# A change to a kernel

A Trainium2 kernel in raw Bass for eight cores. Each change is traced through the code before it is run; then its result is given, and at the end why.

## The inputs

From the reference program:

~~~python
kernel_name = 'mk_macaron_d1_jaxref_1024_54a90f'
def setup_inputs(seed: int = 0):
    np.random.seed(seed)
    _w = jnp.asarray
    def _L0_attn_setup():
        import jax, jax.numpy as jnp
        import numpy as np
        D_IN = 1024
        D_ATT = 1024
        D_OUT = 1024
        N, S = (8, 4096)
        key = jax.random.key(seed)
        ks = jax.random.split(key, 5)
        sc_in = 1.0 / np.sqrt(D_IN)
        sc_att = 1.0 / np.sqrt(D_ATT)
        return {'x': jax.random.normal(ks[0], (N, S, D_IN), dtype=jnp.float32), 'Wq': jax.random.normal(ks[1], (D_IN, D_ATT), dtype=jnp.float32) * sc_in, 'bq': jnp.zeros((D_ATT,), dtype=jnp.float32), 'Wk': jax.random.normal(ks[2], (D_IN, D_ATT), dtype=jnp.float32) * sc_in, 'bk': jnp.zeros((D_ATT,), dtype=jnp.float32), 'Wv': jax.random.normal(ks[3], (D_IN, D_ATT), dtype=jnp.float32) * sc_in, 'bv': jnp.zeros((D_ATT,), dtype=jnp.float32), 'Wo': jax.random.normal(ks[4], (D_ATT, D_OUT), dtype=jnp.float32) * sc_att, 'bo': jnp.zeros((D_OUT,), dtype=jnp.float32)}
    _L0_attn_in = _L0_attn_setup()
    def _L0_ffn_setup():
        import jax, jax.numpy as jnp
        import numpy as np
        D_MODEL = 1024
        key = jax.random.key(seed)
        k_x, k_w, k_a1, k_a2 = jax.random.split(key, 4)
        x = jax.random.normal(k_x, (4, 2048, D_MODEL), dtype=jnp.float32)
        weight = jax.random.normal(k_w, (D_MODEL, D_MODEL), dtype=jnp.float32) * 0.02
        aux_weight1 = jax.random.normal(k_a1, (D_MODEL, D_MODEL), dtype=jnp.float32) * 0.02
        aux_weight2 = jax.random.normal(k_a2, (D_MODEL, D_MODEL), dtype=jnp.float32) * 0.02
        bias = jnp.zeros((D_MODEL,), dtype=jnp.float32)
        return {'x': x, 'weight': weight, 'aux_weight1': aux_weight1, 'aux_weight2': aux_weight2, 'bias': bias}
    _L0_ffn_in = _L0_ffn_setup()
    _d = {
        "L0_attn_x": _L0_attn_in["x"],
        "L0_attn_Wq": _L0_attn_in["Wq"],
        "L0_attn_bq": _L0_attn_in["bq"],
        "L0_attn_Wk": _L0_attn_in["Wk"],
        "L0_attn_bk": _L0_attn_in["bk"],
        "L0_attn_Wv": _L0_attn_in["Wv"],
        "L0_attn_bv": _L0_attn_in["bv"],
        "L0_attn_Wo": _L0_attn_in["Wo"],
        "L0_attn_bo": _L0_attn_in["bo"],
        "L0_ffn_weight": _L0_ffn_in["weight"],
        "L0_ffn_aux_weight1": _L0_ffn_in["aux_weight1"],
        "L0_ffn_aux_weight2": _L0_ffn_in["aux_weight2"],
        "L0_ffn_bias": _L0_ffn_in["bias"],
    }
    _x0 = _d["L0_attn_x"]
    _d["L0_attn_x"] = jax.random.normal(jax.random.fold_in(jax.random.key(seed), 1), (32, 2048, 1024), dtype=_x0.dtype)
    del _x0
    return _d
~~~

## The kernel

This version passes the check below. Parts that the changes do not touch are left out, as marked.

~~~python
import numpy as np
import concourse.bass as bass
import concourse.mybir as mybir
from concourse.bass_utils import run_bass_kernel_spmd
F32 = mybir.dt.float32
BF16 = mybir.dt.bfloat16
AF = mybir.ActivationFunctionType
ALU = mybir.AluOpType
AX = mybir.AxisListType
NCORES = 8
SEQ_PER_CORE = 4
S_LEN = 2048
D = 1024
TILE = 512
NT = SEQ_PER_CORE * S_LEN // TILE
NB = 4 * NT
TPS = S_LEN // TILE
NCH = D // 128
NPE = 6
def build_program():
    nc = bass.Bass("TRN2", target_bir_lowering=False)
    x_d = nc.dram_tensor("x", [SEQ_PER_CORE * S_LEN, D], F32, kind="ExternalInput").ap()
    wt_d = nc.dram_tensor("Wt", [D, D], F32, kind="ExternalInput").ap()
    a1_d = nc.dram_tensor("A1", [D, D], F32, kind="ExternalInput").ap()
    a2_d = nc.dram_tensor("A2", [D, D], F32, kind="ExternalInput").ap()
    wq_d = nc.dram_tensor("Wq", [D, D], F32, kind="ExternalInput").ap()
    wk_d = nc.dram_tensor("Wk", [D, D], F32, kind="ExternalInput").ap()
    wv_d = nc.dram_tensor("Wv", [D, D], F32, kind="ExternalInput").ap()
    wo_d = nc.dram_tensor("Wo", [D, D], F32, kind="ExternalInput").ap()
    bcol_d = {n: nc.dram_tensor(n, [128, NCH], F32, kind="ExternalInput").ap() for n in ("bq", "bk", "bv")}
    brow_d = {n: nc.dram_tensor(n, [D], F32, kind="ExternalInput").ap() for n in ("bo", "bfn")}
    ibf_d = nc.dram_tensor("Ibf", [128, 128], BF16, kind="ExternalInput").ap()
    out_d = nc.dram_tensor("out", [SEQ_PER_CORE * S_LEN, D], F32, kind="ExternalOutput").ap()
    y1sp = nc.dram_tensor("y1sp", [NT, 128, 4 * D], F32, kind="Internal").ap()
    u2sp = nc.dram_tensor("u2sp", [NT, 128, 4 * D], BF16, kind="Internal").ap()
    def sb(name, cols, dt=F32):
        return nc.alloc_sbuf_tensor(name, [128, cols], dt).ap()
    Mb = sb("Mb", NCH * D, BF16)
    W1 = sb("W1", NCH * D, BF16)
    W2 = sb("W2", NCH * D, BF16)
    W3 = sb("W3", NCH * D, BF16)
    XR = [sb(f"xr{i}", 4 * D) for i in range(3)]
    BF, BO = sb("BF", D), sb("BO", D)
    Tr = [sb(f"tr{i}", D) for i in range(4)]
    U = [sb(f"u{i}", D, BF16) for i in range(4)]
    UF = [sb(f"uf{i}", D, BF16) for i in range(4)]
    U2F = [sb(f"u2f{i}", 4 * D, BF16) for i in range(2)]
    ER = [sb(f"er{i}", TILE) for i in range(4)]
    RR = [sb(f"rr{i}", TILE) for i in range(4)]
    W4 = sb("W4", NCH * D, BF16)
    ibf = sb("ibf", 128, BF16)
    bcol = {n: sb(n + "_s", NCH) for n in ("bq", "bk", "bv")}
    KsumP, KVP = sb("KsumP", NCH * NT), sb("KVP", NCH * NT)
    Ksum, KV = sb("Ksum", NCH * SEQ_PER_CORE), sb("KV", NCH * SEQ_PER_CORE)
# ... lines 55 to 58 left out
    nb = [sb(f"nb{i}", 1) for i in range(4)]
    c_mhalf, c_eps6 = sb("c_mhalf", 1), sb("c_eps6", 1)
    Ab = [W1[:, 4 * D * i: 4 * D * i + 4 * D] for i in range(2)]
    Tf = [W2.bitcast(F32)[:, D * i: D * i + D] for i in range(4)]
    PP = [nc.alloc_psum_tensor(f"pp{i}", [128, D], F32).ap() for i in range(4)]
    HB = [PP[i // 2][:, 512 * (i % 2): 512 * (i % 2) + 512] for i in range(8)]
    psT = [HB[6 + i].bitcast(BF16) for i in range(2)]
    sem = nc.alloc_semaphore
    s_ibf, s_bcol, s_bf, s_bo = sem("s_ibf"), sem("s_bcol"), sem("s_bf"), sem("s_bo")
    s_w1 = [[sem(f"s_w1_{h}_{c}") for c in range(NCH)] for h in range(3)]
    s_a2 = [sem(f"s_a2_{c}") for c in range(NCH)]
    s_wk, s_wv, s_wq, s_wo = sem("s_wk"), sem("s_wv"), sem("s_wq"), sem("s_wo")
    s_x = [sem(f"s_x{i}") for i in range(3)]
    s_y1st = [sem(f"s_y1st{i}") for i in range(3)]
    s_u2st = [sem(f"s_u2st{i}") for i in range(2)]
    s_y1ld = [sem(f"s_y1ld{i}") for i in range(3)]
    s_u2ld = [sem(f"s_u2ld{i}") for i in range(2)]
    s_out = [sem(f"s_out{i}") for i in range(3)]
    s_u1t = [sem(f"s_u1t{i}") for i in range(4)]
    s_u2t = [sem(f"s_u2t{i}") for i in range(4)]
    s_u3t = [sem(f"s_u3t{i}") for i in range(4)]
    p_pt, p_m, p_t1, p_f1, p_k, p_v = (sem(n) for n in ("p_pt", "p_m", "p_t1", "p_f1", "p_k", "p_v"))
    p_q, p_o, p_f2 = (sem(n) for n in ("p_q", "p_o", "p_f2"))
    a_nb = sem("a_nb")
    a_pt, a_m, a_t1, a_th1, a_n2, a_kr = (sem(n) for n in ("a_pt", "a_m", "a_t1", "a_th1", "a_n2", "a_kr"))
    a_q, a_ln, a_w, a_g, a_th2 = (sem(n) for n in ("a_q", "a_ln", "a_w", "a_g", "a_th2"))
    v_pt, v_m = sem("v_pt"), sem("v_m")
    v_const, v_s1, v_n1, v_b1, v_y1, v_s2, v_kv, v_sum = (
        sem(n) for n in ("v_const", "v_s1", "v_n1", "v_b1", "v_y1", "v_s2", "v_kv", "v_sum"))
    v_qf, v_V, v_bo, v_y2, v_s3, v_bf, v_out = (
        sem(n) for n in ("v_qf", "v_V", "v_bo", "v_y2", "v_s3", "v_bf", "v_out"))
    g_r1, g_r2, g_n3 = sem("g_r1"), sem("g_r2"), sem("g_n3")
    def yslot(k):
        return (k + 1) % 3
    OPAIR = [PP[3], PP[2], PP[1], PP[3]]
    def qbank(k, c):
        return HB[(0, 1, 6, 7, 2, 3, 4, 5)[c] if k == 0 else (1, 4, 6, 2, 4, 7, 1, 6)[c]]
    def fpair(k, q):
        return PP[(0, 1, 1, 0)[q] if k + 1 < NT else q]
    def U1BUF(b):
        return U[b] if b < 4 else U[b % 2]
# ... lines 100 to 103 left out
    def kbank(c):
        return PP[1 + c % 2][:, 0:512]
    def vbank(c):
        return PP[1 + c % 2][:, 512:1024]
    def sync_program(s):
# ... lines 109 to 121 left out
        load_x(1)
        s.wait_ge(s_wv, 16)
        load_x(2)
        s.dma_start(out=BO, in_=brow_d["bo"].partition_broadcast(128)).then_inc(s_bo, 16)
        for k in range(NT):
            s.wait_ge(v_y1, 4 * (k + 1))
            s.dma_start(out=y1sp[k], in_=XR[k % 3]).then_inc(s_y1st[k % 3], 16)
            for q in range(4):
                s.wait_ge(s_u2t[q], 16 * (k + 1))
            s.dma_start(out=u2sp[k], in_=U2F[k % 2]).then_inc(s_u2st[k % 2], 16)
            if k + 3 < NT:
                s.wait_ge(s_y1st[k % 3], 16 * (k // 3 + 1))
                s.wait_ge(a_n2, 4 * (k + 1))
                load_x(k + 3)
        def load_y1(k):
            s.dma_start(out=XR[yslot(k)], in_=y1sp[k]).then_inc(s_y1ld[yslot(k)], 16)
        def load_u2(k):
            s.dma_start(out=U2F[k % 2], in_=u2sp[k]).then_inc(s_u2ld[k % 2], 16)
        for i in range(3):
            s.wait_ge(s_y1st[i], 16 * ((NT + 2 - i) // 3))
        for i in range(2):
            s.wait_ge(s_u2st[i], 16 * (NT // 2))
        s.wait_ge(a_n2, NB)
        load_y1(0)
        load_y1(1)
        s.wait_ge(p_v, 8 * (NT - 1))
        load_u2(0)
        s.wait_ge(p_v, 8 * NT)
        load_u2(1)
        for k in range(NT + 1):
            if k + 2 < NT:
                s.wait_ge(p_q, 8 * (k + 1))
                load_u2(k + 2)
            if k >= 1:
                for sb_ in range(4):
                    b = 4 * (k - 1) + sb_
                    s.wait_ge(v_out, b + 1)
                    s.dma_start(out=out_d[128 * b:128 * b + 128, :],
                                in_=XR[yslot(k - 1)][:, D * sb_: D * sb_ + D]).then_inc(s_out[yslot(k - 1)], 16)
            if k + 2 < NT:
                if k >= 1:
                    s.wait_ge(s_out[yslot(k - 1)], 64 * ((k - 1) // 3 + 1))
                load_y1(k + 2)
        for i in range(3):
            s.wait_ge(s_out[yslot(i)], 64 * ((NT + 2 - i) // 3))
    def gpsimd_program(g):
        def load_chunk(dst, src, c, done, lo=0, hi=D):
            g.dma_start(out=dst[:, D * c + lo: D * c + hi], in_=src[128 * c: 128 * c + 128, lo:hi]).then_inc(done, 16)
# ... lines 170 to 237 left out
    def tensor_program(t):
# ... lines 239 to 261 left out
        for c in range(NCH):
            t.wait_ge(s_a2[c], 16)
            for m in range(4):
# ... lines 265 to 268 left out
                    ins = m_matmul(m, h, c, HB[2 * m + h])
                if c == NCH - 1:
                    ins.then_inc(p_m, 1)
        def block_matmul(pair, lhs, lcols, rhs):
            for h in range(2):
                for c in range(NCH):
                    ins = t.matmul(out=pair[:, 512 * h: 512 * h + 512], lhsT=lhs[:, lcols(c): lcols(c) + 128],
                                   rhs=rhs[:, D * c + 512 * h: D * c + 512 * h + 512],
                                   start=(c == 0), stop=(c == NCH - 1))
            return ins
        def chunk_matmul(bank, w, c, fm):
            for d in range(NCH):
                ins = t.matmul(out=bank, lhsT=w[:, D * d + 128 * c: D * d + 128 * c + 128],
                               rhs=fm[:, TILE * d: TILE * d + TILE], start=(d == 0), stop=(d == NCH - 1))
            return ins
        def ffn1(b):
            if b >= NPE + 2:
                t.wait_ge(v_b1, b - 1)
# ... lines 287 to 307 left out
        def k_chunk(k, c):
            if c == 0:
                for q in range(4):
                    t.wait_ge(s_u2t[q], 16 * (k + 1))
            n = 8 * k + c
            if n >= 2:
                t.wait_ge(a_kr, n - 1)
            else:
                t.wait_ge(v_b1, 4 + n)
            chunk_matmul(kbank(c), W1, c, U2F[k % 2]).then_inc(p_k, 1)
        def v_chunk(k, c):
            n = 8 * k + c
            if n >= 2:
                t.wait_ge(v_kv, n - 1)
            chunk_matmul(vbank(c), W2, c, U2F[k % 2]).then_inc(p_v, 1)
# ... lines 323 to 357 left out
        u1_transpose(5)
        for b in range(3, NPE):
            ffn1(b)
        t.wait_ge(s_wk, 16)
        for j in range(NB):
            k, q = j // 4, j % 4
            k_chunk(k, 2 * q)
            if j == 0:
                t.wait_ge(s_wv, 16)
            v_chunk(k, 2 * q)
            if j + 6 < NB:
                ffn1(j + 6)
            k_chunk(k, 2 * q + 1)
            v_chunk(k, 2 * q + 1)
        t.wait_ge(s_wq, 16 * NCH)
        def q_chunk(k, c):
            if c == 0:
                t.wait_ge(s_u2ld[k % 2], 16 * (k // 2 + 1))
            if k >= 1:
                if c == 0:
                    if k == 1:
                        t.wait_ge(a_q, 2)
                    else:
                        t.wait_ge(v_bf, 4 * (k - 1))
                elif c == 1:
                    t.wait_ge(v_bo, 4 * (k - 1) + 2)
                elif c in (2, 5):
                    t.wait_ge(v_bo, 4 * k)
                elif c == 3:
                    t.wait_ge(v_bo, 4 * (k - 1) + 3)
                elif c == 4:
                    t.wait_ge(a_q, 8 * k + 2)
                elif c == 6:
                    t.wait_ge(v_bf, 4 * (k - 1) + 1)
                else:
                    t.wait_ge(a_q, 8 * k + 3)
            elif c < 4:
                t.wait_ge(v_b1, NB)
            elif c == 4:
                t.wait_ge(a_kr, 8 * NT - 1)
            elif c == 5:
                t.wait_ge(v_kv, 8 * NT - 1)
            elif c == 6:
                t.wait_ge(a_kr, 8 * NT)
            else:
                t.wait_ge(v_kv, 8 * NT)
            chunk_matmul(qbank(k, c), W3, c, U2F[k % 2]).then_inc(p_q, 1)
        def o_block(k, q):
            if q == 0:
                if k == 0:
                    t.wait_ge(s_wo, 16 * NCH)
                t.wait_ge(a_q, 8 * k + (4 if k == 0 else 8))
            elif q == 1:
                t.wait_ge(a_q, 8 * k + (8 if k == 0 else 5))
                if k >= 1:
                    t.wait_ge(v_bo, 4 * (k - 1) + 2)
            elif q == 2:
                if k == 0:
                    t.wait_ge(a_q, 6)
                else:
                    t.wait_ge(v_bf, 4 * (k - 1) + 3)
            else:
                t.wait_ge(v_bo, 4 * k + 1)
            for h in range(2):
                for c in range(NCH):
                    if q == 0 and h == 0:
                        t.wait_ge(v_V, 8 * k + c + 1)
                    ins = t.matmul(out=OPAIR[q][:, 512 * h: 512 * h + 512],
                                   lhsT=Ab[k % 2][:, TILE * c + 128 * q: TILE * c + 128 * q + 128],
                                   rhs=W4[:, D * c + 512 * h: D * c + 512 * h + 512],
                                   start=(c == 0), stop=(c == NCH - 1))
            ins.then_inc(p_o, 1)
        def ffn2(k, q):
            b = 4 * k + q
            if q == 0:
                if k >= 1:
                    t.wait_ge(v_bf, 4 * k)
                if k + 1 < NT:
                    t.wait_ge(a_q, 8 * (k + 1) + 1)
            elif k + 1 == NT:
                t.wait_ge(v_bo, 4 * k + (3, 2, 4)[q - 1])
            elif q == 1:
                t.wait_ge(a_q, 8 * (k + 1) + 4)
            elif q == 2:
                t.wait_ge(v_bf, b)
            else:
                t.wait_ge(a_q, 8 * (k + 1) + 7)
            t.wait_ge(s_u3t[q], 16 * (k + 1))
            block_matmul(fpair(k, q), UF[b % 4], lambda c: 128 * c, Mb).then_inc(p_f2, 1)
        for k in range(NT):
            q_chunk(k, 0)
            q_chunk(k, 1)
            q_chunk(k, 2)
            if k >= 1:
                ffn2(k - 1, 0)
            q_chunk(k, 3)
            q_chunk(k, 4)
            q_chunk(k, 5)
            q_chunk(k, 6)
            if k >= 1:
                ffn2(k - 1, 1)
            q_chunk(k, 7)
            if k >= 1:
                ffn2(k - 1, 2)
                ffn2(k - 1, 3)
            o_block(k, 0)
            o_block(k, 1)
            o_block(k, 2)
# ... lines 466 to 468 left out
    def scalar_program(a):
# ... lines 470 to 474 left out
        def u1_turn(b):
            a.wait_ge(v_n1, b + 1)
            a.wait_ge(p_f1, b - 3)
            a.dma_start(out=UF[b % 4].rearrange("p (c t) -> p c t", t=128), in_=U1BUF(b),
                        transpose=True).then_inc(s_u1t[b % 4], 16)
# ... lines 480 to 482 left out
        def m_out(m):
            a.wait_ge(p_m, m + 1)
            a.activation(out=Mb[:, D * m: D * m + D], in_=PP[(m - 4) % 3], func=AF.Copy).then_inc(a_m, 1)
# ... lines 486 to 490 left out
        def tanh1(b):
            a.wait_ge(v_b1, b + 1)
            a.activation(out=Tr[b % 4], in_=Tr[b % 4], func=AF.Tanh).then_inc(a_th1, 1)
        def norm2(b):
            a.wait_ge(g_r2, b + 1)
            if b >= 2:
                a.wait_ge(s_u2t[(b - 2) % 4], 16 * ((b - 2) // 4 + 1))
            else:
                a.wait_ge(p_t1, b + 3)
            a.activation(out=nb[b % 4], in_=rs[2][b % 4][:, 2:3], func=AF.Copy,
                         scale=rs[2][b % 4][:, 1:2]).then_inc(a_nb, 1)
            a.wait_ge(a_nb, b + 1)
            a.activation(out=U[2 + b % 2], in_=XR[(b // 4) % 3][:, D * (b % 4): D * (b % 4) + D], func=AF.Identity,
                         bias=nb[b % 4], scale=rs[2][b % 4][:, 1:2]).then_inc(a_n2, 1)
        def u2_turn(b):
            k = b // 4
            a.wait_ge(a_n2, b + 1)
            if k >= 2 and b % 4 == 0:
                a.wait_ge(p_v, 8 * (k - 1))
                a.wait_ge(s_u2st[k % 2], 16 * (k // 2))
            fm = U2F[k % 2].rearrange("p (c t) -> p c t", t=TILE)
            a.dma_start(out=fm[:, :, 128 * (b % 4): 128 * (b % 4) + 128], in_=U[2 + b % 2],
                        transpose=True).then_inc(s_u2t[b % 4], 16)
        def k_out(k, c):
            n = 8 * k + c
            a.wait_ge(p_k, n + 1)
            if n >= 4:
                a.wait_ge(v_kv, n - 3)
            a.activation(out=ER[n % 4], in_=kbank(c), func=AF.Exp, bias=bcol["bk"][:, c:c + 1], scale=1.0)
            a.activation(out=RR[n % 4], in_=kbank(c), func=AF.Relu, bias=bcol["bk"][:, c:c + 1],
                         scale=1.0).then_inc(a_kr, 1)
        m_out(4)
        m_out(5)
# ... lines 524 to 546 left out
        u1_turn(7)
        norm2(4)
        u2_turn(4)
        a.wait_ge(s_bcol, 48)
        for j in range(NB):
            k, q = j // 4, j % 4
            k_out(k, 2 * q)
            if j + 8 < NB:
                u1_turn(j + 8)
            if j + 5 < NB:
                norm2(j + 5)
            if j + 6 < NB:
                tanh1(j + 6)
            k_out(k, 2 * q + 1)
            if j + 5 < NB:
                u2_turn(j + 5)
        a.wait_ge(v_sum, SEQ_PER_CORE)
        def q_out(k, c):
            n = 8 * k + c
            a.wait_ge(p_q, n + 1)
            if n >= 4:
                a.wait_ge(v_V, n - 3)
            else:
                a.wait_ge(v_kv, 8 * NT)
            a.activation(out=ER[n % 4], in_=qbank(k, c), func=AF.Exp, bias=bcol["bq"][:, c:c + 1], scale=1.0)
            a.activation(out=RR[n % 4], in_=qbank(k, c), func=AF.Relu, bias=bcol["bq"][:, c:c + 1],
                         scale=1.0).then_inc(a_q, 1)
        def den_ln(k, c):
            n = 8 * k + c
            i = NCH * (k // TPS) + c
            a.wait_ge(v_qf, n + 1)
            a.activation(out=RR[n % 4], in_=ER[n % 4], func=AF.Ln, bias=c_eps6,
                         scale=Ksum[:, i:i + 1]).then_inc(a_ln, 1)
        def den_inv(k, c):
            n = 8 * k + c
            a.wait_ge(a_ln, n + 1)
            a.activation(out=RR[n % 4], in_=RR[n % 4], func=AF.Exp, scale=-1.0).then_inc(a_w, 1)
        def gelu(k, q):
            b = 4 * k + q
            a.wait_ge(v_bo, b + 1)
            a.activation(out=Tr[b % 4], in_=Tr[b % 4], func=AF.Gelu_apprx_tanh).then_inc(a_g, 1)
        def tanh2(k, q):
            b = 4 * k + q
            a.wait_ge(v_bf, b + 1)
            a.activation(out=Tf[q], in_=Tf[q], func=AF.Tanh).then_inc(a_th2, 1)
        def u3_turn(b):
            a.wait_ge(g_n3, b + 1)
            a.wait_ge(p_f1, NB)
            if b >= 4:
                a.wait_ge(p_f2, b - 3)
            a.dma_start(out=UF[b % 4].rearrange("p (c t) -> p c t", t=128), in_=U[b % 4],
                        transpose=True).then_inc(s_u3t[b % 4], 16)
        for k in range(NT):
            q_out(k, 0)
            q_out(k, 1)
            den_ln(k, 0)
# ... lines 603 to 628 left out
            den_inv(k, 7)
            if k >= 1:
                tanh2(k - 1, 0)
            gelu(k, 0)
            if k >= 1:
                tanh2(k - 1, 1)
                tanh2(k - 1, 2)
                tanh2(k - 1, 3)
            gelu(k, 1)
            gelu(k, 2)
            u3_turn(4 * k + 0)
            gelu(k, 3)
        for q in range(1, 4):
            u3_turn(4 * (NT - 1) + q)
        for q in range(4):
            tanh2(NT - 1, q)
    def vector_program(v):
        v.memset(c_mhalf, -0.5)
        v.memset(c_eps6, 1e-6).then_inc(v_const, 1)
        for h in range(2):
            for m in range(1, NCH, 2):
                v.wait_ge(p_pt, 8 * h + m + 1)
                v.tensor_copy(out=W4[:, D * m + 512 * h: D * m + 512 * h + 512], in_=HB[m]).then_inc(v_pt, 1)
        def moments(rows, w, m):
            v.bn_stats(out=w[:, 0:6], in_=rows[:, 0:512])
# ... lines 654 to 658 left out
        def yrows(b):
            return XR[yslot(b // 4)][:, D * (b % 4): D * (b % 4) + D]
        def stats1(b):
            if b % 4 == 0:
                v.wait_ge(s_x[(b // 4) % 3], 16 * (b // 12 + 1))
            v.wait_ge(v_s1, b)
            moments(xrows(b), bst[0], mv[1][b % 4])
            v.drain()
            v.tensor_scalar(out=rs[1][b % 4][:, 0:1], in0=mv[1][b % 4][:, 1:2], scalar1=1e-5, scalar2=None,
                            op0=ALU.add).then_inc(v_s1, 1)
        def norm1(b):
            v.wait_ge(g_r1, b + 1)
            if b >= NPE + 2:
                v.wait_ge(s_u1t[(b - 2) % 4], turned1(b - 2))
            elif b >= 6:
                v.wait_ge(p_t1, b - 1)
            elif b >= 4:
                v.wait_ge(p_t1, b - 3)
            v.tensor_scalar(out=U1BUF(b), in0=xrows(b), scalar1=mv[1][b % 4][:, 0:1], scalar2=rs[1][b % 4][:, 1:2],
                            op0=ALU.subtract, op1=ALU.mult).then_inc(v_n1, 1)
        def bias1(b):
            v.wait_ge(p_f1, b + 1)
            v.tensor_tensor(out=Tr[b % 4], in0=F1PAIR(b), in1=BF, op=ALU.add).then_inc(v_b1, 1)
        def resid1(b):
            v.wait_ge(a_th1, b + 1)
            v.scalar_tensor_tensor(out=xrows(b), in0=Tr[b % 4], scalar=0.5, in1=xrows(b),
                                   op0=ALU.mult, op1=ALU.add).then_inc(v_y1, 1)
        def stats2(b):
            if b >= 4:
                v.wait_ge(a_n2, b - 3)
            v.wait_ge(v_y1, b + 1)
            v.wait_ge(v_s2, b)
            moments(xrows(b), bst[1], mv[2][b % 4])
            v.drain()
            v.tensor_scalar(out=rs[2][b % 4][:, 2:3], in0=mv[2][b % 4][:, 0:1], scalar1=-1.0, scalar2=None, op0=ALU.mult)
            v.tensor_scalar(out=rs[2][b % 4][:, 0:1], in0=mv[2][b % 4][:, 1:2], scalar1=1e-5, scalar2=None,
                            op0=ALU.add).then_inc(v_s2, 1)
        def k_feature(k, c):
            n = 8 * k + c
            v.wait_ge(a_kr, n + 1)
            v.scalar_tensor_tensor(out=ER[n % 4], in0=ER[n % 4], scalar=1.0, in1=RR[n % 4],
                                   op0=ALU.min, op1=ALU.add, accum_out=KsumP[:, n:n + 1])
            v.drain()
        def kv_product(k, c):
            n = 8 * k + c
            v.wait_ge(p_v, n + 1)
            v.scalar_tensor_tensor(out=RR[n % 4], in0=vbank(c), scalar=1.0, in1=ER[n % 4],
                                   op0=ALU.mult, op1=ALU.mult, accum_out=KVP[:, n:n + 1]).then_inc(v_kv, 1)
        def sequence_sums(i):
            w = NCH * TPS
            Ks, KVs = Ksum[:, NCH * i: NCH * i + NCH], KV[:, NCH * i: NCH * i + NCH]
# ... lines 710 to 755 left out
        norm1(7)
        stats2(5)
        stats1(8)
        for j in range(NB):
            k, q = j // 4, j % 4
            if j + 8 < NB:
                norm1(j + 8)
            k_feature(k, 2 * q)
            kv_product(k, 2 * q)
            if j + 6 < NB:
                bias1(j + 6)
            if j + 9 < NB:
                stats1(j + 9)
            if j + 6 < NB:
                resid1(j + 6)
            k_feature(k, 2 * q + 1)
            kv_product(k, 2 * q + 1)
            if j + 6 < NB:
                stats2(j + 6)
            if j % 16 == 15:
                sequence_sums(j // 16)
        v.wait_ge(v_sum, SEQ_PER_CORE)
        v.wait_ge(s_bo, 16)
        def q_feature(k, c):
            n = 8 * k + c
            v.wait_ge(a_q, n + 1)
            v.scalar_tensor_tensor(out=ER[n % 4], in0=ER[n % 4], scalar=1.0, in1=RR[n % 4],
                                   op0=ALU.min, op1=ALU.add).then_inc(v_qf, 1)
        def attend(k, c):
            n = 8 * k + c
            i = NCH * (k // TPS) + c
            v.wait_ge(a_w, n + 1)
            if k >= 2 and c == 0:
                v.wait_ge(p_o, 4 * (k - 1))
            v.scalar_tensor_tensor(out=Ab[k % 2][:, TILE * c: TILE * c + TILE], in0=ER[n % 4], scalar=KV[:, i:i + 1],
                                   in1=RR[n % 4], op0=ALU.mult, op1=ALU.mult).then_inc(v_V, 1)
        def bias_o(k, q):
            b = 4 * k + q
            v.wait_ge(p_o, b + 1)
            v.tensor_tensor(out=Tr[b % 4], in0=OPAIR[q], in1=BO, op=ALU.add).then_inc(v_bo, 1)
        def resid2(k, q):
            b = 4 * k + q
            if q == 0:
                v.wait_ge(s_y1ld[yslot(k)], 16 * (k // 3 + 1))
            v.wait_ge(a_g, b + 1)
            v.tensor_tensor(out=yrows(b), in0=yrows(b), in1=Tr[b % 4], op=ALU.add).then_inc(v_y2, 1)
        def stats3(b):
            if b >= 4:
                v.wait_ge(g_n3, b - 3)
            v.wait_ge(v_y2, b + 1)
            v.wait_ge(v_s3, b)
            moments(yrows(b), bst[b % 2], mv[2][b % 4]).then_inc(v_s3, 1)
        def bias_f(k, q):
            b = 4 * k + q
            v.wait_ge(p_f2, b + 1)
            if k >= 1:
                v.wait_ge(v_out, b - 3)
            v.tensor_tensor(out=Tf[q], in0=fpair(k, q), in1=BF, op=ALU.add).then_inc(v_bf, 1)
        def resid3(b):
            v.wait_ge(a_th2, b + 1)
            v.wait_ge(g_n3, b + 1)
            v.scalar_tensor_tensor(out=yrows(b), in0=Tf[b % 4], scalar=0.5, in1=yrows(b),
                                   op0=ALU.mult, op1=ALU.add).then_inc(v_out, 1)
        for k in range(NT):
            q_feature(k, 0)
            if k >= 1:
                stats3(4 * (k - 1) + 2)
# ... lines 823 to 850 left out
            if k >= 1:
                bias_f(k - 1, 2)
                bias_f(k - 1, 3)
            bias_o(k, 0)
            if k >= 1:
                resid3(4 * (k - 1) + 0)
            resid2(k, 0)
# ... lines 858 to 861 left out
            resid2(k, 1)
            resid2(k, 2)
            stats3(4 * k + 1)
        stats3(NB - 2)
        resid2(NT - 1, 3)
        stats3(NB - 1)
        resid3(NB - 7)
        resid3(NB - 6)
        resid3(NB - 5)
        for q in range(4):
            bias_f(NT - 1, q)
            if q >= 1:
                resid3(NB - 5 + q)
        resid3(NB - 1)
    with nc.Block() as block:
        block.sync(sync_program)
        block.gpsimd(gpsimd_program)
# ... lines 879 to 882 left out
def kernel(L0_attn_x, L0_attn_Wq, L0_attn_bq, L0_attn_Wk, L0_attn_bk,
# ... lines 884 to 891 left out
    W = np.asarray(L0_ffn_weight, np.float32)
# ... lines 893 to 917 left out
~~~

## The check

Each version is built for the chip and then run in the instruction-level simulator with its race detector on. The run must end, and the outputs must be finite and agree with the reference within bounds. A version can fail by a data race, a semaphore race, a deadlock, NaN or inf, wrong values, a read of memory that it has not written, or a refusal by the build. The simulator fills memory that was never written with NaN and refuses most reads of bytes that still belong to an earlier tile.

## Change 1, to the kernel above

~~~diff
--- before.py
+++ after.py
@@ -17,6 +17,7 @@
 TPS = S_LEN // TILE
 NCH = D // 128
 NPE = 6
+KLATE = 8 * NT - 10
 def build_program():
     nc = bass.Bass("TRN2", target_bir_lowering=False)
     x_d = nc.dram_tensor("x", [SEQ_PER_CORE * S_LEN, D], F32, kind="ExternalInput").ap()
@@ -59,6 +60,7 @@
     nb = [sb(f"nb{i}", 1) for i in range(4)]
     c_mhalf, c_eps6 = sb("c_mhalf", 1), sb("c_eps6", 1)
     Ab = [W1[:, 4 * D * i: 4 * D * i + 4 * D] for i in range(2)]
+    Q0F = [Tr[i].bitcast(BF16) for i in range(2)]
     Tf = [W2.bitcast(F32)[:, D * i: D * i + D] for i in range(4)]
     PP = [nc.alloc_psum_tensor(f"pp{i}", [128, D], F32).ap() for i in range(4)]
     HB = [PP[i // 2][:, 512 * (i % 2): 512 * (i % 2) + 512] for i in range(8)]
@@ -72,27 +74,34 @@
     s_y1st = [sem(f"s_y1st{i}") for i in range(3)]
     s_u2st = [sem(f"s_u2st{i}") for i in range(2)]
     s_y1ld = [sem(f"s_y1ld{i}") for i in range(3)]
+    s_q0f = sem("s_q0f")
     s_u2ld = [sem(f"s_u2ld{i}") for i in range(2)]
     s_out = [sem(f"s_out{i}") for i in range(3)]
     s_u1t = [sem(f"s_u1t{i}") for i in range(4)]
     s_u2t = [sem(f"s_u2t{i}") for i in range(4)]
     s_u3t = [sem(f"s_u3t{i}") for i in range(4)]
     p_pt, p_m, p_t1, p_f1, p_k, p_v = (sem(n) for n in ("p_pt", "p_m", "p_t1", "p_f1", "p_k", "p_v"))
-    p_q, p_o, p_f2 = (sem(n) for n in ("p_q", "p_o", "p_f2"))
+    p_q, p_o, p_f2, p_last = (sem(n) for n in ("p_q", "p_o", "p_f2", "p_last"))
     a_nb = sem("a_nb")
     a_pt, a_m, a_t1, a_th1, a_n2, a_kr = (sem(n) for n in ("a_pt", "a_m", "a_t1", "a_th1", "a_n2", "a_kr"))
     a_q, a_ln, a_w, a_g, a_th2 = (sem(n) for n in ("a_q", "a_ln", "a_w", "a_g", "a_th2"))
     v_pt, v_m = sem("v_pt"), sem("v_m")
     v_const, v_s1, v_n1, v_b1, v_y1, v_s2, v_kv, v_sum = (
         sem(n) for n in ("v_const", "v_s1", "v_n1", "v_b1", "v_y1", "v_s2", "v_kv", "v_sum"))
-    v_qf, v_V, v_bo, v_y2, v_s3, v_bf, v_out = (
-        sem(n) for n in ("v_qf", "v_V", "v_bo", "v_y2", "v_s3", "v_bf", "v_out"))
+    v_qf, v_V, v_bo, v_y2, v_s3, v_bf, v_out, v_last = (
+        sem(n) for n in ("v_qf", "v_V", "v_bo", "v_y2", "v_s3", "v_bf", "v_out", "v_last"))
     g_r1, g_r2, g_n3 = sem("g_r1"), sem("g_r2"), sem("g_n3")
     def yslot(k):
         return (k + 1) % 3
     OPAIR = [PP[3], PP[2], PP[1], PP[3]]
     def qbank(k, c):
-        return HB[(0, 1, 6, 7, 2, 3, 4, 5)[c] if k == 0 else (1, 4, 6, 2, 4, 7, 1, 6)[c]]
+        return HB[(0, 1, 6, 7)[c % 4] if k == 0 else (1, 4, 6, 2, 4, 7, 1, 6)[c]]
+    def attended(k):
+        return U2F[0] if k == 0 else Ab[k % 2]
+    def kslot(n):
+        return n % 4 if n < KLATE else n % 2
+    def qslot(n):
+        return 2 + n % 2 if n < NCH else n % 4
     def fpair(k, q):
         return PP[(0, 1, 1, 0)[q] if k + 1 < NT else q]
     def U1BUF(b):
@@ -126,6 +135,10 @@
         for k in range(NT):
             s.wait_ge(v_y1, 4 * (k + 1))
             s.dma_start(out=y1sp[k], in_=XR[k % 3]).then_inc(s_y1st[k % 3], 16)
+            if k == NT - 1:
+                s.wait_ge(s_u2st[0], 16)
+                for i in range(2):
+                    s.dma_start(out=Q0F[i], in_=u2sp[0][:, 2 * D * i: 2 * D * i + 2 * D]).then_inc(s_q0f, 16)
             for q in range(4):
                 s.wait_ge(s_u2t[q], 16 * (k + 1))
             s.dma_start(out=u2sp[k], in_=U2F[k % 2]).then_inc(s_u2st[k % 2], 16)
@@ -144,26 +157,34 @@
         s.wait_ge(a_n2, NB)
         load_y1(0)
         load_y1(1)
-        s.wait_ge(p_v, 8 * (NT - 1))
-        load_u2(0)
         s.wait_ge(p_v, 8 * NT)
         load_u2(1)
         for k in range(NT + 1):
             if k + 2 < NT:
-                s.wait_ge(p_q, 8 * (k + 1))
+                if k == 0:
+                    s.wait_ge(p_o, 4)
+                else:
+                    s.wait_ge(p_q, 8 * (k + 1))
                 load_u2(k + 2)
             if k >= 1:
                 for sb_ in range(4):
                     b = 4 * (k - 1) + sb_
-                    s.wait_ge(v_out, b + 1)
-                    s.dma_start(out=out_d[128 * b:128 * b + 128, :],
-                                in_=XR[yslot(k - 1)][:, D * sb_: D * sb_ + D]).then_inc(s_out[yslot(k - 1)], 16)
+                    if b < NB - 1:
+                        s.wait_ge(v_out, b + 1)
+                        s.dma_start(out=out_d[128 * b:128 * b + 128, :],
+                                    in_=XR[yslot(k - 1)][:, D * sb_: D * sb_ + D]).then_inc(s_out[yslot(k - 1)], 16)
+                    else:
+                        for h in range(2):
+                            s.wait_ge(v_last, h + 1)
+                            s.dma_start(out=out_d[128 * b:128 * b + 128, 512 * h: 512 * h + 512],
+                                        in_=XR[yslot(k - 1)][:, D * sb_ + 512 * h: D * sb_ + 512 * h + 512],
+                                        ).then_inc(s_out[yslot(k - 1)], 16)
             if k + 2 < NT:
                 if k >= 1:
                     s.wait_ge(s_out[yslot(k - 1)], 64 * ((k - 1) // 3 + 1))
                 load_y1(k + 2)
         for i in range(3):
-            s.wait_ge(s_out[yslot(i)], 64 * ((NT + 2 - i) // 3))
+            s.wait_ge(s_out[yslot(i)], 64 * ((NT + 2 - i) // 3) + (16 if yslot(i) == yslot(NT - 1) else 0))
     def gpsimd_program(g):
         def load_chunk(dst, src, c, done, lo=0, hi=D):
             g.dma_start(out=dst[:, D * c + lo: D * c + hi], in_=src[128 * c: 128 * c + 128, lo:hi]).then_inc(done, 16)
@@ -269,13 +290,6 @@
                     ins = m_matmul(m, h, c, HB[2 * m + h])
                 if c == NCH - 1:
                     ins.then_inc(p_m, 1)
-        def block_matmul(pair, lhs, lcols, rhs):
-            for h in range(2):
-                for c in range(NCH):
-                    ins = t.matmul(out=pair[:, 512 * h: 512 * h + 512], lhsT=lhs[:, lcols(c): lcols(c) + 128],
-                                   rhs=rhs[:, D * c + 512 * h: D * c + 512 * h + 512],
-                                   start=(c == 0), stop=(c == NCH - 1))
-            return ins
         def chunk_matmul(bank, w, c, fm):
             for d in range(NCH):
                 ins = t.matmul(out=bank, lhsT=w[:, D * d + 128 * c: D * d + 128 * c + 128],
@@ -358,25 +372,16 @@
         u1_transpose(5)
         for b in range(3, NPE):
             ffn1(b)
-        t.wait_ge(s_wk, 16)
-        for j in range(NB):
-            k, q = j // 4, j % 4
-            k_chunk(k, 2 * q)
-            if j == 0:
-                t.wait_ge(s_wv, 16)
-            v_chunk(k, 2 * q)
-            if j + 6 < NB:
-                ffn1(j + 6)
-            k_chunk(k, 2 * q + 1)
-            v_chunk(k, 2 * q + 1)
-        t.wait_ge(s_wq, 16 * NCH)
         def q_chunk(k, c):
             if c == 0:
-                t.wait_ge(s_u2ld[k % 2], 16 * (k // 2 + 1))
+                if k == 0:
+                    t.wait_ge(s_q0f, 32)
+                else:
+                    t.wait_ge(s_u2ld[k % 2], 16 * ((k + 1) // 2))
             if k >= 1:
                 if c == 0:
                     if k == 1:
-                        t.wait_ge(a_q, 2)
+                        t.wait_ge(a_q, 6)
                     else:
                         t.wait_ge(v_bf, 4 * (k - 1))
                 elif c == 1:
@@ -393,28 +398,30 @@
                     t.wait_ge(a_q, 8 * k + 3)
             elif c < 4:
                 t.wait_ge(v_b1, NB)
-            elif c == 4:
-                t.wait_ge(a_kr, 8 * NT - 1)
-            elif c == 5:
-                t.wait_ge(v_kv, 8 * NT - 1)
-            elif c == 6:
-                t.wait_ge(a_kr, 8 * NT)
             else:
-                t.wait_ge(v_kv, 8 * NT)
-            chunk_matmul(qbank(k, c), W3, c, U2F[k % 2]).then_inc(p_q, 1)
+                t.wait_ge(a_q, c - 3)
+            if k == 0:
+                for d in range(NCH):
+                    ins = t.matmul(out=qbank(k, c), lhsT=W3[:, D * d + 128 * c: D * d + 128 * c + 128],
+                                   rhs=Q0F[d // 4][:, TILE * (d % 4): TILE * (d % 4) + TILE],
+                                   start=(d == 0), stop=(d == NCH - 1))
+                ins.then_inc(p_q, 1)
+            else:
+                chunk_matmul(qbank(k, c), W3, c, U2F[k % 2]).then_inc(p_q, 1)
         def o_block(k, q):
             if q == 0:
                 if k == 0:
                     t.wait_ge(s_wo, 16 * NCH)
-                t.wait_ge(a_q, 8 * k + (4 if k == 0 else 8))
+                t.wait_ge(a_q, 8 * k + 8)
             elif q == 1:
-                t.wait_ge(a_q, 8 * k + (8 if k == 0 else 5))
-                if k >= 1:
+                if k == 0:
+                    t.wait_ge(a_kr, 8 * NT)
+                    t.wait_ge(v_kv, 8 * NT)
+                else:
+                    t.wait_ge(a_q, 8 * k + 5)
                     t.wait_ge(v_bo, 4 * (k - 1) + 2)
             elif q == 2:
-                if k == 0:
-                    t.wait_ge(a_q, 6)
-                else:
+                if k >= 1:
                     t.wait_ge(v_bf, 4 * (k - 1) + 3)
             else:
                 t.wait_ge(v_bo, 4 * k + 1)
@@ -423,7 +430,7 @@
                     if q == 0 and h == 0:
                         t.wait_ge(v_V, 8 * k + c + 1)
                     ins = t.matmul(out=OPAIR[q][:, 512 * h: 512 * h + 512],
-                                   lhsT=Ab[k % 2][:, TILE * c + 128 * q: TILE * c + 128 * q + 128],
+                                   lhsT=attended(k)[:, TILE * c + 128 * q: TILE * c + 128 * q + 128],
                                    rhs=W4[:, D * c + 512 * h: D * c + 512 * h + 512],
                                    start=(c == 0), stop=(c == NCH - 1))
             ins.then_inc(p_o, 1)
@@ -443,23 +450,51 @@
             else:
                 t.wait_ge(a_q, 8 * (k + 1) + 7)
             t.wait_ge(s_u3t[q], 16 * (k + 1))
-            block_matmul(fpair(k, q), UF[b % 4], lambda c: 128 * c, Mb).then_inc(p_f2, 1)
-        for k in range(NT):
+            for h in range(2):
+                for c in range(NCH):
+                    ins = t.matmul(out=fpair(k, q)[:, 512 * h: 512 * h + 512], lhsT=UF[b % 4][:, 128 * c: 128 * c + 128],
+                                   rhs=Mb[:, D * c + 512 * h: D * c + 512 * h + 512],
+                                   start=(c == 0), stop=(c == NCH - 1))
+                if b == NB - 1:
+                    ins.then_inc(p_last, 1)
+            if b < NB - 1:
+                ins.then_inc(p_f2, 1)
+        t.wait_ge(s_wk, 16)
+        for j in range(NB - 5):
+            k, q = j // 4, j % 4
+            k_chunk(k, 2 * q)
+            if j == 0:
+                t.wait_ge(s_wv, 16)
+            v_chunk(k, 2 * q)
+            if j + 6 < NB:
+                ffn1(j + 6)
+            k_chunk(k, 2 * q + 1)
+            v_chunk(k, 2 * q + 1)
+        t.wait_ge(s_wq, 16 * NCH)
+        q_chunk(0, 0)
+        for q in range(4):
+            k_chunk(NT - 1, 2 * q)
+            v_chunk(NT - 1, 2 * q)
+            q_chunk(0, 2 * q + 1)
+            k_chunk(NT - 1, 2 * q + 1)
+            v_chunk(NT - 1, 2 * q + 1)
+            if q < 3:
+                q_chunk(0, 2 * q + 2)
+        for q in range(4):
+            o_block(0, q)
+        for k in range(1, NT):
             q_chunk(k, 0)
             q_chunk(k, 1)
             q_chunk(k, 2)
-            if k >= 1:
-                ffn2(k - 1, 0)
+            ffn2(k - 1, 0)
             q_chunk(k, 3)
             q_chunk(k, 4)
             q_chunk(k, 5)
             q_chunk(k, 6)
-            if k >= 1:
-                ffn2(k - 1, 1)
+            ffn2(k - 1, 1)
             q_chunk(k, 7)
-            if k >= 1:
-                ffn2(k - 1, 2)
-                ffn2(k - 1, 3)
+            ffn2(k - 1, 2)
+            ffn2(k - 1, 3)
             o_block(k, 0)
             o_block(k, 1)
             o_block(k, 2)
@@ -514,10 +549,12 @@
         def k_out(k, c):
             n = 8 * k + c
             a.wait_ge(p_k, n + 1)
-            if n >= 4:
+            if n >= KLATE:
+                a.wait_ge(v_kv, n - 1)
+            elif n >= 4:
                 a.wait_ge(v_kv, n - 3)
-            a.activation(out=ER[n % 4], in_=kbank(c), func=AF.Exp, bias=bcol["bk"][:, c:c + 1], scale=1.0)
-            a.activation(out=RR[n % 4], in_=kbank(c), func=AF.Relu, bias=bcol["bk"][:, c:c + 1],
+            a.activation(out=ER[kslot(n)], in_=kbank(c), func=AF.Exp, bias=bcol["bk"][:, c:c + 1], scale=1.0)
+            a.activation(out=RR[kslot(n)], in_=kbank(c), func=AF.Relu, bias=bcol["bk"][:, c:c + 1],
                          scale=1.0).then_inc(a_kr, 1)
         m_out(4)
         m_out(5)
@@ -547,40 +584,30 @@
         u1_turn(7)
         norm2(4)
         u2_turn(4)
-        a.wait_ge(s_bcol, 48)
-        for j in range(NB):
-            k, q = j // 4, j % 4
-            k_out(k, 2 * q)
-            if j + 8 < NB:
-                u1_turn(j + 8)
-            if j + 5 < NB:
-                norm2(j + 5)
-            if j + 6 < NB:
-                tanh1(j + 6)
-            k_out(k, 2 * q + 1)
-            if j + 5 < NB:
-                u2_turn(j + 5)
-        a.wait_ge(v_sum, SEQ_PER_CORE)
         def q_out(k, c):
             n = 8 * k + c
             a.wait_ge(p_q, n + 1)
-            if n >= 4:
-                a.wait_ge(v_V, n - 3)
+            if k == 0:
+                if c < 2:
+                    a.wait_ge(v_kv, KLATE)
+                else:
+                    a.wait_ge(v_V, c - 1)
             else:
                 a.wait_ge(v_kv, 8 * NT)
-            a.activation(out=ER[n % 4], in_=qbank(k, c), func=AF.Exp, bias=bcol["bq"][:, c:c + 1], scale=1.0)
-            a.activation(out=RR[n % 4], in_=qbank(k, c), func=AF.Relu, bias=bcol["bq"][:, c:c + 1],
+                a.wait_ge(v_V, n - 3)
+            a.activation(out=ER[qslot(n)], in_=qbank(k, c), func=AF.Exp, bias=bcol["bq"][:, c:c + 1], scale=1.0)
+            a.activation(out=RR[qslot(n)], in_=qbank(k, c), func=AF.Relu, bias=bcol["bq"][:, c:c + 1],
                          scale=1.0).then_inc(a_q, 1)
         def den_ln(k, c):
             n = 8 * k + c
             i = NCH * (k // TPS) + c
             a.wait_ge(v_qf, n + 1)
-            a.activation(out=RR[n % 4], in_=ER[n % 4], func=AF.Ln, bias=c_eps6,
+            a.activation(out=RR[qslot(n)], in_=ER[qslot(n)], func=AF.Ln, bias=c_eps6,
                          scale=Ksum[:, i:i + 1]).then_inc(a_ln, 1)
         def den_inv(k, c):
             n = 8 * k + c
             a.wait_ge(a_ln, n + 1)
-            a.activation(out=RR[n % 4], in_=RR[n % 4], func=AF.Exp, scale=-1.0).then_inc(a_w, 1)
+            a.activation(out=RR[qslot(n)], in_=RR[qslot(n)], func=AF.Exp, scale=-1.0).then_inc(a_w, 1)
         def gelu(k, q):
             b = 4 * k + q
             a.wait_ge(v_bo, b + 1)
@@ -596,7 +623,46 @@
                 a.wait_ge(p_f2, b - 3)
             a.dma_start(out=UF[b % 4].rearrange("p (c t) -> p c t", t=128), in_=U[b % 4],
                         transpose=True).then_inc(s_u3t[b % 4], 16)
-        for k in range(NT):
+        a.wait_ge(s_bcol, 48)
+        for j in range(NB - 5):
+            k, q = j // 4, j % 4
+            k_out(k, 2 * q)
+            if j + 8 < NB:
+                u1_turn(j + 8)
+            if j + 5 < NB:
+                norm2(j + 5)
+            if j + 6 < NB:
+                tanh1(j + 6)
+            k_out(k, 2 * q + 1)
+            if j + 5 < NB:
+                u2_turn(j + 5)
+        a.wait_ge(v_sum, 1)
+        q_out(0, 0)
+        k_out(NT - 1, 0)
+        den_ln(0, 0)
+        q_out(0, 1)
+        k_out(NT - 1, 1)
+        den_inv(0, 0)
+        den_ln(0, 1)
+        q_out(0, 2)
+        for q in range(1, 4):
+            k_out(NT - 1, 2 * q)
+            den_inv(0, 2 * q - 1)
+            den_ln(0, 2 * q)
+            q_out(0, 2 * q + 1)
+            k_out(NT - 1, 2 * q + 1)
+            den_inv(0, 2 * q)
+            den_ln(0, 2 * q + 1)
+            if q < 3:
+                q_out(0, 2 * q + 2)
+        den_inv(0, 7)
+        a.wait_ge(v_sum, SEQ_PER_CORE)
+        gelu(0, 0)
+        gelu(0, 1)
+        gelu(0, 2)
+        u3_turn(0)
+        gelu(0, 3)
+        for k in range(1, NT):
             q_out(k, 0)
             q_out(k, 1)
             den_ln(k, 0)
@@ -629,19 +695,33 @@
             den_inv(k, 7)
             if k >= 1:
                 tanh2(k - 1, 0)
-            gelu(k, 0)
-            if k >= 1:
+            if k + 1 < NT:
+                gelu(k, 0)
                 tanh2(k - 1, 1)
                 tanh2(k - 1, 2)
                 tanh2(k - 1, 3)
-            gelu(k, 1)
-            gelu(k, 2)
-            u3_turn(4 * k + 0)
-            gelu(k, 3)
-        for q in range(1, 4):
-            u3_turn(4 * (NT - 1) + q)
-        for q in range(4):
+                gelu(k, 1)
+                gelu(k, 2)
+                u3_turn(4 * k)
+                gelu(k, 3)
+            else:
+                tanh2(k - 1, 1)
+                tanh2(k - 1, 2)
+                gelu(k, 0)
+                tanh2(k - 1, 3)
+                gelu(k, 1)
+                u3_turn(4 * k)
+                gelu(k, 2)
+                u3_turn(4 * k + 1)
+                gelu(k, 3)
+        u3_turn(NB - 2)
+        u3_turn(NB - 1)
+        for q in range(3):
             tanh2(NT - 1, q)
+        for h in range(2):
+            a.wait_ge(v_bf, NB + h)
+            a.activation(out=Tf[3][:, 512 * h: 512 * h + 512], in_=Tf[3][:, 512 * h: 512 * h + 512],
+                         func=AF.Tanh).then_inc(a_th2, 1)
     def vector_program(v):
         v.memset(c_mhalf, -0.5)
         v.memset(c_eps6, 1e-6).then_inc(v_const, 1)
@@ -696,13 +776,13 @@
         def k_feature(k, c):
             n = 8 * k + c
             v.wait_ge(a_kr, n + 1)
-            v.scalar_tensor_tensor(out=ER[n % 4], in0=ER[n % 4], scalar=1.0, in1=RR[n % 4],
+            v.scalar_tensor_tensor(out=ER[kslot(n)], in0=ER[kslot(n)], scalar=1.0, in1=RR[kslot(n)],
                                    op0=ALU.min, op1=ALU.add, accum_out=KsumP[:, n:n + 1])
             v.drain()
         def kv_product(k, c):
             n = 8 * k + c
             v.wait_ge(p_v, n + 1)
-            v.scalar_tensor_tensor(out=RR[n % 4], in0=vbank(c), scalar=1.0, in1=ER[n % 4],
+            v.scalar_tensor_tensor(out=RR[kslot(n)], in0=vbank(c), scalar=1.0, in1=ER[kslot(n)],
                                    op0=ALU.mult, op1=ALU.mult, accum_out=KVP[:, n:n + 1]).then_inc(v_kv, 1)
         def sequence_sums(i):
             w = NCH * TPS
@@ -756,39 +836,25 @@
         norm1(7)
         stats2(5)
         stats1(8)
-        for j in range(NB):
-            k, q = j // 4, j % 4
-            if j + 8 < NB:
-                norm1(j + 8)
-            k_feature(k, 2 * q)
-            kv_product(k, 2 * q)
-            if j + 6 < NB:
-                bias1(j + 6)
-            if j + 9 < NB:
-                stats1(j + 9)
-            if j + 6 < NB:
-                resid1(j + 6)
-            k_feature(k, 2 * q + 1)
-            kv_product(k, 2 * q + 1)
-            if j + 6 < NB:
-                stats2(j + 6)
-            if j % 16 == 15:
-                sequence_sums(j // 16)
-        v.wait_ge(v_sum, SEQ_PER_CORE)
-        v.wait_ge(s_bo, 16)
         def q_feature(k, c):
             n = 8 * k + c
             v.wait_ge(a_q, n + 1)
-            v.scalar_tensor_tensor(out=ER[n % 4], in0=ER[n % 4], scalar=1.0, in1=RR[n % 4],
+            v.scalar_tensor_tensor(out=ER[qslot(n)], in0=ER[qslot(n)], scalar=1.0, in1=RR[qslot(n)],
                                    op0=ALU.min, op1=ALU.add).then_inc(v_qf, 1)
         def attend(k, c):
             n = 8 * k + c
             i = NCH * (k // TPS) + c
             v.wait_ge(a_w, n + 1)
-            if k >= 2 and c == 0:
-                v.wait_ge(p_o, 4 * (k - 1))
-            v.scalar_tensor_tensor(out=Ab[k % 2][:, TILE * c: TILE * c + TILE], in0=ER[n % 4], scalar=KV[:, i:i + 1],
-                                   in1=RR[n % 4], op0=ALU.mult, op1=ALU.mult).then_inc(v_V, 1)
+            if c == 0:
+                if k == 0:
+                    v.wait_ge(p_v, 8 * (NT - 1))
+                    v.wait_ge(s_u2st[0], 16 * (NT // 2))
+                elif k == 1:
+                    v.wait_ge(p_k, 8 * NT)
+                else:
+                    v.wait_ge(p_o, 4 * (k - 1))
+            v.scalar_tensor_tensor(out=attended(k)[:, TILE * c: TILE * c + TILE], in0=ER[qslot(n)], scalar=KV[:, i:i + 1],
+                                   in1=RR[qslot(n)], op0=ALU.mult, op1=ALU.mult).then_inc(v_V, 1)
         def bias_o(k, q):
             b = 4 * k + q
             v.wait_ge(p_o, b + 1)
@@ -816,7 +882,57 @@
             v.wait_ge(g_n3, b + 1)
             v.scalar_tensor_tensor(out=yrows(b), in0=Tf[b % 4], scalar=0.5, in1=yrows(b),
                                    op0=ALU.mult, op1=ALU.add).then_inc(v_out, 1)
-        for k in range(NT):
+        for j in range(NB - 5):
+            k, q = j // 4, j % 4
+            if j + 8 < NB:
+                norm1(j + 8)
+            k_feature(k, 2 * q)
+            kv_product(k, 2 * q)
+            if j + 6 < NB:
+                bias1(j + 6)
+            if j + 9 < NB:
+                stats1(j + 9)
+            if j + 6 < NB:
+                resid1(j + 6)
+            k_feature(k, 2 * q + 1)
+            kv_product(k, 2 * q + 1)
+            if j + 6 < NB:
+                stats2(j + 6)
+            if j % 16 == 15:
+                sequence_sums(j // 16)
+        v.wait_ge(v_sum, 1)
+        q_feature(0, 0)
+        k_feature(NT - 1, 0)
+        kv_product(NT - 1, 0)
+        q_feature(0, 1)
+        k_feature(NT - 1, 1)
+        kv_product(NT - 1, 1)
+        attend(0, 0)
+        q_feature(0, 2)
+        for q in range(1, 4):
+            k_feature(NT - 1, 2 * q)
+            kv_product(NT - 1, 2 * q)
+            attend(0, 2 * q - 1)
+            q_feature(0, 2 * q + 1)
+            k_feature(NT - 1, 2 * q + 1)
+            kv_product(NT - 1, 2 * q + 1)
+            attend(0, 2 * q)
+            if q < 3:
+                q_feature(0, 2 * q + 2)
+        attend(0, 7)
+        sequence_sums(SEQ_PER_CORE - 1)
+        v.wait_ge(v_sum, SEQ_PER_CORE)
+        v.wait_ge(s_bo, 16)
+        bias_o(0, 0)
+        resid2(0, 0)
+        stats3(0)
+        bias_o(0, 1)
+        bias_o(0, 2)
+        bias_o(0, 3)
+        resid2(0, 1)
+        resid2(0, 2)
+        stats3(1)
+        for k in range(1, NT):
             q_feature(k, 0)
             if k >= 1:
                 stats3(4 * (k - 1) + 2)
@@ -851,6 +967,8 @@
             if k >= 1:
                 bias_f(k - 1, 2)
                 bias_f(k - 1, 3)
+            if k + 1 == NT:
+                break
             bias_o(k, 0)
             if k >= 1:
                 resid3(4 * (k - 1) + 0)
@@ -862,17 +980,41 @@
             resid2(k, 1)
             resid2(k, 2)
             stats3(4 * k + 1)
+        last = NT - 1
+        bias_o(last, 0)
+        resid3(NB - 8)
+        resid2(last, 0)
+        stats3(NB - 4)
+        bias_o(last, 1)
+        resid2(last, 1)
+        stats3(NB - 3)
+        bias_o(last, 2)
+        bias_o(last, 3)
+        resid2(last, 2)
         stats3(NB - 2)
-        resid2(NT - 1, 3)
+        resid2(last, 3)
         stats3(NB - 1)
+        bias_f(last, 0)
         resid3(NB - 7)
         resid3(NB - 6)
+        bias_f(last, 1)
         resid3(NB - 5)
-        for q in range(4):
-            bias_f(NT - 1, q)
-            if q >= 1:
-                resid3(NB - 5 + q)
-        resid3(NB - 1)
+        resid3(NB - 4)
+        bias_f(last, 2)
+        resid3(NB - 3)
+        for h in range(2):
+            v.wait_ge(p_last, h + 1)
+            if h == 0:
+                v.wait_ge(v_out, NB - 4)
+            v.tensor_tensor(out=Tf[3][:, 512 * h: 512 * h + 512], in0=fpair(last, 3)[:, 512 * h: 512 * h + 512],
+                            in1=BF[:, 512 * h: 512 * h + 512], op=ALU.add).then_inc(v_bf, 1)
+            if h == 0:
+                resid3(NB - 2)
+        for h in range(2):
+            v.wait_ge(a_th2, NB + h)
+            y = yrows(NB - 1)[:, 512 * h: 512 * h + 512]
+            v.scalar_tensor_tensor(out=y, in0=Tf[3][:, 512 * h: 512 * h + 512], scalar=0.5, in1=y,
+                                   op0=ALU.mult, op1=ALU.add).then_inc(v_last, 1)
     with nc.Block() as block:
         block.sync(sync_program)
         block.gpsimd(gpsimd_program)
~~~

### Trace

1. Hunks in order.
- `KLATE = 8 * NT - 10`: with NT = 4*2048/512 = 16 it is 118.
- `Q0F`: BF16 views of Tr[0] and Tr[1]. New semaphores are s_q0f, p_last and v_last.
- `qbank` for k = 0 cycles HB 0, 1, 6, 7. `attended(0)` is U2F[0]. `kslot` and `qslot` index ER/RR.
- sync: two Q0F loads at k = NT-1; load_u2(0) is removed; load_u2(2) waits p_o; the last output block goes out in halves on v_last.
- tensor: block_matmul is inlined into ffn2; q_chunk, o_block and their waits change; the K/V loop is cut to `range(NB - 5)`, followed by a tail that mixes tile 15 K/V with tile 0 Q.
- scalar and vector: the same loop cut and mixed tail; slots change; the final tile is reordered and its last block halved.

2. Q0F size and lifetime. Tr[i] is 1024 FP32, so 2048 BF16, and `u2sp[0][:, 2 * D * i: 2 * D * i + 2 * D]` is 2048 wide. Are the Tr readers finished? sync first passes `s.wait_ge(v_y1, 4 * (k + 1))` at k = 15, that is 64. resid1(63) is the last reader of any Tr in the FFN1 phase, and it sits at j = 57, inside a 59-trip loop. Tr is next written by bias_o(0, 0), behind p_o, which needs tile 0's Q.

3. Source of Q0F. `s.wait_ge(s_u2st[0], 16)` covers the tile 0 store. By then sync has seen s_u2t for tile 14, and u2_turn(56) was gated by `a.wait_ge(s_u2st[k % 2], 16 * (k // 2))` = 112. The store is therefore complete, and the Trainium skill makes the full increment the signal that data has landed. q_chunk(0, 0) waits `t.wait_ge(s_q0f, 32)`, the sum of both loads. Chunk d reads Q0F[d // 4] at 512*(d % 4), matching the u2sp column 512*d.

4. First Q bank. q_chunk(0, 0) writes HB[0], in PP[0]. K/V use PP[1] and PP[2] through `kbank` and `vbank`. The FFN1 pair definition is left out, but `t.wait_ge(v_b1, NB)` has every bias1 finished. v_b1 reaches 64 at j = 57. Satisfiable and ordered.

5. First Q slots. `qslot(0)` = 2. q_out(0, 0) waits `a.wait_ge(v_kv, KLATE)` = 118, so all K chunks with n below 118 have released ER[2] and RR[2]. Vector supplies `v_sum` >= 1 from the sequence_sums calls at j = 15, 31 and 47; its body is left out, but the passing code counts v_sum to SEQ_PER_CORE = 4 over four calls.

6. The K/V loop by hand, tensor side. NB = 64, so `for j in range(NB - 5):` runs j = 0..58.
- j = 0: k = 0, q = 0, n = 0 and 1.
- j = 30: k = 7, q = 2, n = 60 and 61.
- j = 58: k = 14, q = 2, n = 116 and 117.

Each chunk increments p_k and p_v once, so both stop at 118. ffn1(j + 6) ends with ffn1(63) at j = 57, so nothing from FFN1 is lost.

7. Which chunks does the tail supply? Its lines are `k_chunk(NT - 1, 2 * q)` and `k_chunk(NT - 1, 2 * q + 1)` for q = 0..3: n = 120..127. Tile 14 chunks 6 and 7, n = 118 and 119, belong to j = 59. Is j = 59 issued elsewhere? Between the loop and the tail on tensor there are only `t.wait_ge(s_wq, 16 * NCH)` and `q_chunk(0, 0)`. The total is 118 + 8 = 126 chunks out of 128.

8. The same count on scalar. `for j in range(NB - 5):` gives k_out for n = 0..117, so a_kr = 118. norm2 and u2_turn reach block 63 at j = 58, so s_u2t for tile 15 is complete. After the loop come `a.wait_ge(v_sum, 1)`, `q_out(0, 0)` and `k_out(NT - 1, 0)`. No k_out(14, 6) or k_out(14, 7) stands between them.

9. The same count on vector. The loop ends with kv_product n = 117 and v_kv = 118. Then come `v.wait_ge(v_sum, 1)`, `q_feature(0, 0)` and `k_feature(NT - 1, 0)`. Tile 14's last two chunks are absent here too. The three engines agree on what they skip, so the question is whether the waits, which use absolute n, notice.

10. Semaphores at the junction. Tensor runs q_chunk(0, 0), then k_chunk(15, 0). With c = 0 it passes s_u2t >= 256 on all four. Then n = 120 takes `t.wait_ge(a_kr, n - 1)` = 119, while a_kr is 118. Only k_out increments a_kr. Scalar's next one is k_out(15, 0), which begins with `a.wait_ge(p_k, n + 1)` = 121, while p_k is 118. Only k_chunk increments p_k, and tensor's next is the one waiting. This is a closed cycle: tensor needs a_kr 119 from scalar, and scalar needs p_k 121 from tensor.

11. Could any other increment break the cycle? Vector halts at `v.wait_ge(a_kr, n + 1)` = 121. sync gets past tile 15's u2 store and the reload waits, then halts at `s.wait_ge(p_v, 8 * NT)` = 128. Neither touches a_kr or p_k. Even past the first wait, p_k would be 119 after k_chunk(15, 0), still short of 121. The left-out program parts printed as gaps lie before these loops or after the tail on each of the three engines, and so cannot insert work at this point.

12. Is anything met earlier? In the trips j = 0..58 `kslot(n)` equals n % 4 because n < 118, and `n >= KLATE` is never true, so these trips keep the former accesses and waits. The new accesses before the stall are the Q0F loads, q_chunk(0, 0), q_out(0, 0) and q_feature(0, 0); steps 2 to 5 order them. q_feature(0, 0) waits a_q >= 1 and stays in slot 2. The operands there are ordinary: BF16 SBUF stationary and moving, 512 FP32 in one bank.

13. Later places, briefly. attend(0, 0) writes U2F[0] behind p_v >= 120 and s_u2st[0] >= 128; the tile 1 write to Ab[1], inside W1, waits p_k 128. The halves of the last block use p_last, v_bf 64 and 65, a_th2 64 and 65, and v_last 1 and 2, which count consistently. s_out gains 16 for the extra half. None of these is reached in a run.

14. Weighing. The new early accesses are ordered, and no legality fault shows. Two K/V chunks of tile 14 are issued by no engine while the waits of tile 15's K/V chunks count them. The stall does not depend on timing: tensor, scalar and vector stop at the start of tile 15's K pass on every schedule. The forecast is a deadlock there.

Verdict before the run: it deadlocks (chance of passing: 3 in 100).

### Result

The version deadlocked.

~~~text
DeadlockException: Deadlock detected!
simulate(): machine quiescent with 5 timeline(s) still parked — deadlock:
  Core 0: ACT waits for PE, PE waits for ACT.
  Core 0: ACT is stuck at I-10112 (EventSemaphore, just before kernel.py:556): p_k (Sem173) is 118 and must be >= 121. PE I-5120 (Matmult, kernel.py:295) would add 1, but comes 8 instructions after I-5112, where PE is stuck; 7 more instructions would add to it.
  Core 0: PE is stuck at I-5112 (EventSemaphore, just before kernel.py:295): a_kr (Sem185) is 118 and must be >= 119. ACT I-10115 (Activation, kernel.py:557) would add 1, but comes 3 instructions after I-10112, where ACT is stuck; 7 more instructions would add to it.
  Core 0: SP is stuck at I-234 (EventSemaphore, just before kernel.py:152): p_v (Sem174) is 118 and must be >= 128. PE I-5129 (Matmult, kernel.py:295) would add 1, but comes 17 instructions after I-5112, where PE is stuck; 7 more instructions would add to it. What has yet to be added would bring it only to 126.
  Core 0: DVE is stuck at I-13983 (EventSemaphore, just before kernel.py:779): a_kr (Sem185) is 118 and must be >= 121. ACT I-10115 (Activation, kernel.py:557) would add 1, but comes 3 instructions after I-10112, where ACT is stuck; 7 more instructions would add to it.
  Core 0: PL is stuck at I-873 (EventSemaphore, just before kernel.py:244): v_s3 (Sem205) is 0 and must be >= 1. DVE I-14074 (BNStatsAggregate, kernel.py:736) would add 1, but comes 91 instructions after I-13983, where DVE is stuck; 63 more instructions would add to it.
~~~

## Trying a fix

Step 7 found the fault and step 10 the cycle: PE I-5112 needs a_kr 119, ACT I-10112 needs p_k 121, both stand at 118. SP's "only to 126" against 128 confirms two missing chunks. All three `range(NB - 5)` loops must include j = 59.

~~~diff
--- before.py
+++ after.py
@@ -461,5 +461,5 @@
                 ins.then_inc(p_f2, 1)
         t.wait_ge(s_wk, 16)
-        for j in range(NB - 5):
+        for j in range(NB - 4):
             k, q = j // 4, j % 4
             k_chunk(k, 2 * q)
@@ -625,5 +625,5 @@
                         transpose=True).then_inc(s_u3t[b % 4], 16)
         a.wait_ge(s_bcol, 48)
-        for j in range(NB - 5):
+        for j in range(NB - 4):
             k, q = j // 4, j % 4
             k_out(k, 2 * q)
@@ -883,5 +883,5 @@
             v.scalar_tensor_tensor(out=yrows(b), in0=Tf[b % 4], scalar=0.5, in1=yrows(b),
                                    op0=ALU.mult, op1=ALU.add).then_inc(v_out, 1)
-        for j in range(NB - 5):
+        for j in range(NB - 4):
             k, q = j // 4, j % 4
             if j + 8 < NB:
~~~

Trip 59 issues n = 118 and 119, so p_k, p_v, a_kr and v_kv reach 120 before the tail and 128 after it. Those chunks take slots 0 and 1 behind v_kv 117 and 118, leaving slots 2 and 3 to q_out. The risk is a fault in the mixed tail or the last tile, never reached before, or in a left-out line; the printed waits there count out, so a pass is likely. Chance of passing: 88 in 100.

The patched version passed the check.

The run confirms that trip 59 on all three engines removes the deadlock, and that the mixed tail and the last tile, never reached before, pass too. The patched version was not run on a chip. The patch cures the fault and gives up no part of the change; chunks 118 and 119 alternate between two slots because `KLATE` stays 118. The three hunks were tested together only. The forecast leaned in part on left-out lines and said so.

## Why change 1 failed

The deciding rule comes from the code: a wait is met only by increments that are issued, and the waits use the absolute n = 8 * k + c, so chunk numbers skipped by every engine still count. In the passing kernel one loop over all NB trips left no gap. A chip would hang too; the Trainium skill's page on debugging hangs names unsatisfiable semaphore waits as a usual cause (not run).

The trace in hindsight. The forecast was right by the real cause. Steps 7 to 10 decided it, and step 7's total and step 11's wait for p_v 128 also match the message.

Step 5 leaned on the left-out body of sequence_sums and step 4 on the left-out FFN1 pair; ACT reaching its p_k wait shows that v_sum 1, v_kv 118 and q_chunk(0, 0) were all passed. Step 13's later places were not reached in the failing run; the patched version ran through them and passed. The trace named no second fault, and none showed.

To carry over. When a loop is cut and its end moved into a hand-written tail, list the chunk numbers that loop and tail issue on each engine, and check them for a gap against waits that count by absolute chunk number.
